# A change to a kernel

A Trainium2 kernel in Tile for eight cores. Each change is traced through the code before it is run; then its result is given, and at the end why.

## The inputs

From the reference program:

~~~python
kernel_name = 'mk_macaron_d2_jaxref_r8_38b5b1'
~~~

The reference program's inputs, by name, type and shape, before any split over the cores:

~~~text
L0_attn_x: bfloat16 [8, 256, 128]
L0_attn_w_q: bfloat16 [128, 128]
L0_attn_w_k: bfloat16 [128, 128]
L0_attn_w_v: bfloat16 [128, 128]
L0_attn_w_o: bfloat16 [128, 128]
L0_ffn_W_in: bfloat16 [128, 128]
L0_ffn_in_norm_w: bfloat16 [128]
L0_ffn_Wr: bfloat16 [8, 128]
L0_ffn_expert_bias: bfloat16 [8]
L0_ffn_Wg: bfloat16 [8, 512, 128]
L0_ffn_Wu: bfloat16 [8, 512, 128]
L0_ffn_Wd: bfloat16 [8, 128, 512]
L0_ffn_enorm_w: bfloat16 [8, 128]
L0_ffn_out_norm_w: bfloat16 [128]
L0_ffn_W_out: bfloat16 [128, 128]
L1_attn_W_uv: bfloat16 [128, 256]
L1_attn_W_o: bfloat16 [128, 128]
L1_attn_rpe_in_w: bfloat16 [1, 32]
L1_attn_rpe_hid_w: bfloat16 [3, 32, 32]
L1_attn_rpe_ln_g: bfloat16 [3, 32]
L1_attn_rpe_ln_b: bfloat16 [3, 32]
L1_attn_rpe_out_w: bfloat16 [32, 128]
L1_attn_decay_gamma: bfloat16 [128]
L1_ffn_W_r: bfloat16 [128, 128]
L1_ffn_W_k: bfloat16 [128, 128]
L1_ffn_W_v: bfloat16 [128, 128]
L1_ffn_mu_r: bfloat16 [128]
L1_ffn_mu_k: bfloat16 [128]
~~~

## The kernel

This version passes the check below.

~~~python
import numpy as np
import ml_dtypes
import concourse.bass as bass
from concourse import mybir
F32 = mybir.dt.float32
BF = mybir.dt.bfloat16
I32 = mybir.dt.int32
U32 = mybir.dt.uint32
ALU = mybir.AluOpType
ACT = mybir.ActivationFunctionType
AX = mybir.AxisListType
LN_EPS = 1e-5
RMS_EPS = float(np.finfo(np.float32).eps)
SCALE = 8 ** -0.5
V_SCALE, SUM_MIN, SUM_MAX = 2.0 ** -20, 1e-33, 1e31
def input_shard_spec():
    return {"L0_attn_x": (("core_a", "core_b", "hbm"), None, None)}
def _consts():
    n = np.arange(256)[:, None].astype(np.float64)
    f = np.arange(256)[None, :] + 0.5
    th = 2 * np.pi * n * f / 512
    C, S = np.cos(th), np.sin(th)
    fwd = np.concatenate([C, -S], axis=1)
    inv = np.concatenate([C, -S], axis=1).T / 256.0
    bf = ml_dtypes.bfloat16
    fwd = fwd.reshape(128, 1024)
    inv = inv.reshape(4, 128, 128, 2).transpose(1, 0, 3, 2).reshape(128, 1024)
    big = np.concatenate([fwd, inv], axis=1).astype(bf)
    p = np.arange(128)
    ncol = np.stack([2 * p, 2 * p + 1], axis=1)
    mask = np.stack([((p % 32) // 8 == j) for j in range(4)], axis=1)
    iota8 = np.tile(np.arange(8), (128, 1))
    f32c = np.concatenate([ncol, mask, iota8], axis=1).astype(np.float32)
    return big, f32c
def kernel(tc, ins, outs):
    nc = tc.nc
    out = outs[0]
    bigc, f32c = _consts()
    bigc_d = nc.inline_tensor(bigc, name="bigc")
    f32c_d = nc.inline_tensor(f32c, name="f32c")
    V, A, G, T, S = nc.vector, nc.scalar, nc.gpsimd, nc.tensor, nc.sync
    with tc.sbuf_pool(name="w", bufs=1) as wp, tc.sbuf_pool(name="sm", bufs=2) as sm, \
            tc.sbuf_pool(name="act", bufs=3) as ap_, tc.psum_pool(name="ps", bufs=4) as pp:
        def ps(shape, dt=F32, tag="g"):
            return pp.tile(shape, dt, name="ps_" + tag, tag=tag, bufs={"g": 2, "u": 3, "y": 2, "o": 1}[tag])
        x = wp.tile([128, 2, 128], F32, name="x")
        xb = wp.tile([128, 2, 128], BF, name="xb")
        S.dma_start(out=xb[:], in_=ins["L0_attn_x"][0].rearrange("(p c) d -> p c d", c=2))
        cf = wp.tile([128, f32c.shape[1]], F32, name="cf")
        cb = wp.tile([128, bigc.shape[1]], BF, name="cb")
        w_n = wp.tile([128, 9, 128], BF, name="w_n")
        wr_n = wp.tile([8, 128], BF, name="wr_n")
        rows = wp.tile([8, 128], BF, name="rows")
        ncol, mask, iota8 = cf[:, 0:2], cf[:, 2:6], cf[:, 6:14]
        Fwd = cb[:, 0:1024].rearrange("p (c f) -> p c f", c=2)
        Inv = cb[:, 1024:2048].rearrange("p (t n) -> p t n", t=4)
        A.dma_start(out=w_n[:, 0, :], in_=ins["L0_ffn_W_in"][:, :])
        A.dma_start(out=cf[:], in_=f32c_d[:, :])
        tc.keep_in_program_order(A.preload_act_table(ACT.Silu))
        idf_t = wp.tile([128, 128], F32, name="idf")
        idb_t = wp.tile([128, 128], BF, name="idb")
        idf, idb = idf_t[:], idb_t[:]
        G.memset(idf, 0.0)
        G.affine_select(out=idf, in_=idf, compare_op=ALU.not_equal, fill=1.0, base=0, pattern=[[-1, 128]],
                        channel_multiplier=1)
        V.tensor_copy(idb, idf)
        ebias = wp.tile([128, 8], BF, name="ebias")
        hidb = wp.tile([32, 3, 32], BF, name="hidb")
        outw = wp.tile([32, 128], BF, name="outw")
        lngb = wp.tile([128, 6, 32], BF, name="lngb")
        winb = wp.tile([128, 1, 32], BF, name="winb")
        gmr = wp.tile([1, 128], BF, name="gmr")
        for o_, i_ in ((rows[0:1, :], ins["L0_ffn_in_norm_w"][None, :]),
                       (wr_n[:], ins["L0_ffn_Wr"][:, :]),
                       (ebias[:], ins["L0_ffn_expert_bias"][:].partition_broadcast(128)),
                       (winb[:], ins["L1_attn_rpe_in_w"][:, :].partition_broadcast(128)),
                       (lngb[:, 0:3, :], ins["L1_attn_rpe_ln_g"][:, :].partition_broadcast(128)),
                       (lngb[:, 3:6, :], ins["L1_attn_rpe_ln_b"][:, :].partition_broadcast(128)),
                       (hidb[:], ins["L1_attn_rpe_hid_w"].rearrange("l f o -> f l o")),
                       (outw[:], ins["L1_attn_rpe_out_w"][:, :]),
                       (gmr[:], ins["L1_attn_decay_gamma"][None, :])):
            G.dma_start(out=o_, in_=i_)
        gT, uT, dT = [], [], []
        enw = wp.tile([128, 8, 128], BF, name="enw")
        for e in range(4):
            g_ = wp.tile([128, 8, 128], BF, name=f"wgT{e}")
            u_ = wp.tile([128, 8, 128], BF, name=f"wuT{e}")
            d_ = wp.tile([128, 4, 256], BF, name=f"wdT{e}")
            for t_, nme in ((g_, "L0_ffn_Wg"), (u_, "L0_ffn_Wu")):
                S.dma_start_transpose(t_[:].rearrange("p c f -> p (c f)"),
                                      ins[nme][2 * e:2 * e + 2].rearrange("e f d -> (e f) d"))
            S.dma_start_transpose(d_[:], ins["L0_ffn_Wd"][2 * e:2 * e + 2].rearrange("e d f -> (e d) f"))
            gT.append(g_); uT.append(u_); dT.append(d_)
            if e == 0:
                S.dma_start(out=enw[:], in_=ins["L0_ffn_enorm_w"][:, :].partition_broadcast(128))
        for i, nme in enumerate(["L0_ffn_out_norm_w", "L1_ffn_mu_r", "L1_ffn_mu_k"]):
            S.dma_start(out=rows[1 + i:2 + i, :], in_=ins[nme][None, :])
        S.dma_start(out=cb[:, 0:2048], in_=bigc_d[:, 0:2048])
        for i, nme in enumerate(["L0_ffn_W_out", "L0_attn_w_q", "L0_attn_w_k", "L0_attn_w_v", "L0_attn_w_o",
                                 "L1_ffn_W_r", "L1_ffn_W_k", "L1_ffn_W_v"]):
            S.dma_start(out=w_n[:, 1 + i, :], in_=ins[nme][:, :])
        wuv = wp.tile([128, 256], BF, name="wuv")
        S.dma_start(out=wuv[:], in_=ins["L1_attn_W_uv"][:, :])
        wo1 = wp.tile([128, 128], BF, name="wo1")
        S.dma_start(out=wo1[:], in_=ins["L1_attn_W_o"][:, :])
        mhalf = wp.tile([128, 64], F32, name="mhalf")
        G.memset(mhalf[:], -0.5)
        onesd = wp.tile([128, 2], BF, name="onesd")
        G.memset(onesd[:], 1.0 / 128)
        V.tensor_copy(x[:], xb[:])
        wst = sm.tile([128, 6], F32, name="wst")
        wmv = sm.tile([128, 2], F32, name="wmv")
        wic = sm.tile([128, 128], F32, name="wic")
        V.bn_stats(wst[:], w_n[:, 0, :])
        V.bn_aggr(wmv[:], wst[:])
        V.tensor_scalar(wic[:], w_n[:, 0, :], wmv[:, 0:1], None, ALU.subtract)
        wip = ps([128, 128], tag="g")
        T.transpose(wip[:], wic[:], idf)
        w_inT = wp.tile([128, 128], F32, name="w_inT")
        A.copy(w_inT[:], wip[:])
        pwr = ps([128, 16], BF, "g")
        T.transpose(pwr[:, 0:8], wr_n[:], idb[0:8, 0:8])
        wrT = wp.tile([128, 8], F32, name="wrT")
        A.copy(wrT[:], pwr[:, 0:8])
        T.transpose(pwr[:, 8:9], rows[0:1, :], idb[0:1, 0:1])
        cols = wp.tile([128, 4], F32, name="cols")
        gmc = wp.tile([128, 1], F32, name="gmc")
        T.transpose(pwr[:, 10:11], gmr[:], idb[0:1, 0:1])
        inwc = wp.tile([128, 1], F32, name="inwc")
        A.copy(inwc[:], pwr[:, 8:9])
        A.copy(gmc[:], pwr[:, 10:11])
        inw = inwc[:]
        onw, mur, muk = (cols[:, i:i + 1] for i in range(1, 4))
        onwh = wp.tile([128, 1], F32, name="onwh")
        mur1 = wp.tile([128, 2], F32, name="mur1")
        W = {}
        def tr4(g0, names, tag):
            tp = ps([128, 4, 128], BF, tag)
            wt = wp.tile([128, 4, 128], BF, name="wt%d" % g0)
            for i in range(4):
                T.transpose(tp[:, i, :], w_n[:, g0 + i, :], idb)
            V.tensor_copy(wt[:], tp[:])
            for i in range(4):
                W[names[i]] = wt[:, i, :]
        def scaled(src, sc, nme):
            o = wp.tile([128, 128], BF, name=nme)
            V.tensor_scalar_mul(o[:], src, sc)
            W[nme] = o[:]
        def weights_a():
            tr4(1, ("w_outT", "wqT", "wkT", "wvT"), "g")
            pc = ps([128, 8], BF, "g")
            T.transpose(pc[:, 0:4], rows[0:4, :], idb[0:4, 0:4])
            V.tensor_copy(cols[:], pc[:, 0:4])
            V.tensor_scalar_mul(onwh[:], onw, 0.5)
            scaled(W["w_outT"], onwh[:], "w_outS")
        def weights_b():
            tr4(5, ("woT", "wr", "wk", "wv"), "y")
            V.tensor_scalar(mur1[:], cols[:, 2:4], -1.0, 1.0, ALU.mult, ALU.add)
            scaled(W["wr"], mur, "wrA"), scaled(W["wr"], mur1[:, 0:1], "wrB")
            scaled(W["wk"], muk, "wkA"), scaled(W["wk"], mur1[:, 1:2], "wkB")
            scaled(W["wv"], 0.25, "wvR")
            cj = wp.tile([128, 128], BF, name="cj")
            V.tensor_scalar_add(cj[:], idb, -1.0 / 128)
            wp_ = ps([128, 128], tag="y")
            T.matmul(wp_[:], cj[:], wuv[:, 128:256], start=True, stop=True)
            wvc = wp.tile([128, 128], BF, name="wvc")
            V.tensor_copy(wvc[:], wp_[:])
            W["wvc"] = wvc[:]
        def rsqrt(o, i, eps):
            shp = list(o.shape)
            V.tensor_scalar_add(o, i, eps)
            n = int(np.prod(shp[1:]))
            e_ = mhalf[:, 0:n]
            if len(shp) == 3:
                e_ = e_.rearrange("p (a b) -> p a b", a=shp[1])
            return G.tensor_tensor(o, o, e_, ALU.pow)
        Tr2 = wp.tile([128, 4, 128], F32, name="Tr2")
        TiN = wp.tile([128, 4, 128], F32, name="TiN")
        def position_kernel():
            def silu2(o, src, shape):
                th = sm.tile(shape, F32, name="th_rpe%d" % shape[0])
                A.activation(th[:], src, ACT.Tanh, scale=0.5)
                V.scalar_tensor_tensor(o, th[:], 1.0, src, ALU.add, ALU.mult)
            def normed(h, i):
                st = sm.tile([128, 2, 6], F32, name="st_r")
                mv = sm.tile([128, 2, 2], F32, name="mv_r")
                rs = sm.tile([128, 2], F32, name="rs_r")
                hn = sm.tile([128, 2, 32], F32, name="hn_r")
                hb = sm.tile([128, 2, 32], BF, name="hb_r")
                for c in range(2):
                    V.bn_stats(st[:, c, :], h[:, c, :])
                for c in range(2):
                    V.bn_aggr(mv[:, c, :], st[:, c, :])
                rsqrt(rs[:], mv[:, :, 1], 4 * LN_EPS)
                for c in range(2):
                    V.tensor_scalar(hn[:, c, :], h[:, c, :], mv[:, c, 0:1], rs[:, c:c + 1], ALU.subtract, ALU.mult)
                V.tensor_mul(hn[:], hn[:], lngb[:, i:i + 1, :].to_broadcast([128, 2, 32]))
                V.tensor_add(hb[:], hn[:], lngb[:, 3 + i:4 + i, :].to_broadcast([128, 2, 32]))
                return hb
            gp = wp.tile([128, 256], F32, name="gp")
            g2 = wp.tile([128, 8], F32, name="g2")
            A.activation(g2[:, 0:1], gmc[:], ACT.Tanh, scale=0.5)
            V.tensor_scalar(g2[:, 0:1], g2[:, 0:1], 0.005, 0.995, ALU.mult, ALU.add)
            G.memset(gp[:, 0:1], 1.0)
            for k in range(8):
                w_ = 1 << k
                V.tensor_scalar_mul(gp[:, w_:2 * w_], gp[:, 0:w_], g2[:, k:k + 1])
                if k < 7:
                    V.tensor_mul(g2[:, k + 1:k + 2], g2[:, k:k + 1], g2[:, k:k + 1])
            h0 = sm.tile([128, 2, 32], F32, name="h0_rpe")
            for c in range(2):
                V.tensor_scalar_mul(h0[:, c, :], winb[:, 0, :], ncol[:, c:c + 1])
            h = sm.tile([128, 2, 32], F32, name="h_rpe")
            silu2(h[:], h0[:], [128, 2, 32])
            hb = normed(h, 0)
            yield
            for i in range(3):
                hp = ps([32, 2, 128], BF, "y")
                for c in range(2):
                    T.transpose(hp[:, c, :], hb[:, c, :], idb)
                hT = sm.tile([32, 2, 128], BF, name="hT_r")
                V.tensor_copy(hT[:], hp[:])
                yield
                if i < 2:
                    op = ps([128, 2, 32], tag="y")
                    for c in range(2):
                        T.matmul(op[:, c, :], hT[:, c, :], hidb[:, i, :], start=True, stop=True)
                    h = sm.tile([128, 2, 32], F32, name="h_rpe")
                    silu2(h[:], op[:], [128, 2, 32])
                    hb = normed(h, i + 1)
                else:
                    op = ps([32, 2, 128], tag="g")
                    T.matmul(op[:], hidb[:, i, :], hT[:], start=True, stop=True)
                    h = sm.tile([32, 2, 128], BF, name="h3_rpe")
                    silu2(h[:], op[:], [32, 2, 128])
                yield
            tp = ps([128, 256], tag="g")
            T.matmul(tp[:], outw[:], h[:], start=True, stop=True)
            td = sm.tile([128, 256], BF, name="td")
            V.scalar_tensor_tensor(td[:].rearrange("d (c p) -> d c p", c=2), tp[:].rearrange("d (c p) -> d c p", c=2),
                                   0.5, gp[:].rearrange("d (p c) -> d c p", c=2), ALU.mult, ALU.mult)
            yield
            tq = ps([128, 2, 128], BF, "g")
            for c in range(2):
                T.transpose(tq[:, c, :], td[:, 128 * c:128 * c + 128], idb)
            tdec = sm.tile([128, 2, 128], BF, name="tdec")
            V.tensor_copy(tdec[:], tq[:])
            yield
            tf = ps([128, 4, 128], tag="g")
            for t in range(4):
                for c in range(2):
                    T.matmul(tf[:, t, :], Fwd[:, c, 128 * t:128 * t + 128], tdec[:, c, :], start=c == 0, stop=c == 1)
            A.copy(Tr2[:, 0:2, :], tf[:, 0:2, :])
            A.mul(TiN[:, 0:2, :], tf[:, 2:4, :], -1.0)
            A.copy(TiN[:, 2:4, :], tf[:, 2:4, :])
            G.tensor_copy(Tr2[:, 2:4, :], Tr2[:, 0:2, :])
        def layernorm_T(x, dt, hold=False, ret_rstd=False):
            st = sm.tile([128, 2, 6], F32, name="st")
            mv = sm.tile([128, 2, 2], F32, name="mv")
            rstd = sm.tile([128, 2], F32, name="rstd")
            z = sm.tile([128, 2, 128], dt, name="z" + dt.name)
            for c in range(2):
                V.bn_stats(st[:, c, :], x[:, c, :])
                V.bn_aggr(mv[:, c, :], st[:, c, :])
            last = rsqrt(rstd[:], mv[:, :, 1], LN_EPS)
            if hold:
                tc.hold_ready_signals([list(range(8))], behind=last.ins)
            p_ = ps([128, 2, 128], dt, "y")
            for c in range(2):
                V.tensor_scalar(z[:, c, :], x[:, c, :], mv[:, c, 0:1], rstd[:, c:c + 1], ALU.subtract, ALU.mult)
                T.transpose(p_[:, c, :], z[:, c, :], idf if dt == F32 else idb)
            return (p_, rstd) if ret_rstd else p_
        def new_x():
            return sm.tile([128, 2, 128], F32, name="xr")
        def moe(x, xb_in=None, hook=None):
            st = sm.tile([128, 2, 6], F32, name="st")
            mv = sm.tile([128, 2, 2], F32, name="mv")
            ve = sm.tile([128, 2], F32, name="ve")
            if xb_in is None:
                xp = ps([128, 2, 128])
            else:
                xp = ps([128, 2, 128], BF)
            zT = sm.tile([128, 2, 128], F32, name="zTf")
            for c in range(2):
                T.transpose(xp[:, c, :], (x if xb_in is None else xb_in)[:, c, :], idf if xb_in is None else idb)
            A.copy(zT[:], xp[:])
            for c in range(2):
                V.bn_stats(st[:, c, :], x[:, c, :])
                V.bn_aggr(mv[:, c, :], st[:, c, :])
            V.tensor_scalar(ve[:], mv[:, :, 1], LN_EPS, RMS_EPS, ALU.add, ALU.mult)
            ri = sm.tile([128, 2], F32, name="ri")
            hs = sm.tile([128, 2, 128], F32, name="hs")
            sq = sm.tile([128, 2, 128], BF, name="sqh")
            hT = sm.tile([128, 256], BF, name="hT")
            hTf = sm.tile([128, 256], F32, name="hTf")
            hps = [ps([128, 128], tag="u") for _ in range(2)]
            for c in range(2):
                T.matmul(hps[c][:], zT[:, c, :], w_inT[:], start=True, stop=True)
                A.activation(sq[:, c, :], hps[c][:], ACT.Square, scale=128 ** -0.5, accum_out=ri[:, c:c + 1])
            G.tensor_add(ri[:], ri[:], ve[:])
            G.tensor_tensor(ri[:], ri[:], mhalf[:, 0:2], ALU.pow)
            hts = [ps([128, 128], tag="y") for _ in range(2)]
            for c in range(2):
                V.tensor_scalar_mul(hs[:, c, :], hps[c][:], ri[:, c:c + 1])
                T.transpose(hts[c][:], hs[:, c, :], idf)
            V.tensor_scalar_mul(hT[:, 0:128], hts[0][:], inw)
            A.mul(hT[:, 128:256], hts[1][:], inw)
            V.tensor_scalar_mul(hTf[:, 128:256], hts[1][:], inw)
            A.mul(hTf[:, 0:128], hts[0][:], inw)
            gt = sm.tile([128, 2, 8], F32, name="gt")
            def router():
                lp = ps([128, 2, 8])
                for c in range(2):
                    T.matmul(lp[:, c, :], hTf[:, 128 * c:128 * c + 128], wrT[:], start=True, stop=True)
                lg = sm.tile([128, 2, 8], F32, name="lg")
                lb = sm.tile([128, 2, 8], F32, name="lb")
                V.tensor_copy(lg[:], lp[:])
                G.tensor_add(lb[:], lg[:], ebias[:, None, :].to_broadcast([128, 2, 8]))
                m8 = sm.tile([128, 2, 8], F32, name="m8")
                ix = sm.tile([128, 2, 8], U32, name="ix")
                ixf = sm.tile([128, 2, 8], F32, name="ixf")
                for c in range(2):
                    V.max(m8[:, c, :], lb[:, c, :])
                    V.max_index(ix[:, c, :], m8[:, c, :], lb[:, c, :])
                G.tensor_copy(ixf[:], ix[:])
                o1 = sm.tile([128, 2, 8], F32, name="o1")
                o2 = sm.tile([128, 2, 8], F32, name="o2")
                D = sm.tile([128, 2, 8], F32, name="D")
                M = sm.tile([128, 2, 8], F32, name="M")
                io = iota8[:, None, :].to_broadcast([128, 2, 8])
                V.tensor_tensor(o1[:], io, ixf[:, :, 0:1].to_broadcast([128, 2, 8]), ALU.is_equal)
                V.tensor_tensor(o2[:], io, ixf[:, :, 1:2].to_broadcast([128, 2, 8]), ALU.is_equal)
                G.tensor_sub(D[:], o1[:], o2[:])
                G.tensor_add(M[:], o1[:], o2[:])
                dl = sm.tile([128, 2, 8], F32, name="dl")
                G.tensor_mul(dl[:], D[:], lg[:])
                ds = sm.tile([128, 2], F32, name="ds")
                V.reduce_sum(ds[:], dl[:], AX.X)
                A.activation(ds[:], ds[:], ACT.Tanh, scale=0.5)
                G.tensor_mul(gt[:], D[:], ds[:, :, None].to_broadcast([128, 2, 8]))
                G.tensor_add(gt[:], gt[:], M[:])
                G.tensor_scalar_mul(gt[:], gt[:], 0.5)
            ot = ps([128, 256], tag="o")
            ss = sm.tile([128, 8, 2], F32, name="ss")
            act, yps, tmps = {}, {}, {}
            def gate_up(e, hf):
                gp = ps([128, 2, 256])
                up = ps([128, 2, 256], tag="u")
                for w, o in ((gT, gp), (uT, up)):
                    for j in range(2):
                        T.matmul(o[:, j, :], w[e // 2][:, 4 * (e % 2) + 2 * hf + j, :], hT[:], start=True, stop=True)
                return gp, up
            def silu_mul(e, hf, gp, up):
                sg = ap_.tile([128, 2, 256], BF, name="sg")
                A.activation(sg[:], gp[:], ACT.Silu)
                V.tensor_mul(act[e][:, 2 * hf:2 * hf + 2, :], sg[:], up[:])
            def down(e):
                yps[e] = yp = ps([128, 2, 128], tag="y")
                for c in range(2):
                    for k in range(4):
                        T.matmul(yp[:, c, :], act[e][:, k, 128 * c:128 * c + 128],
                                 dT[e // 2][:, k, 128 * (e % 2):128 * (e % 2) + 128], start=k == 0, stop=k == 3)
            def squares(e):
                for c in range(2):
                    junk = ap_.tile([128, 128], BF, name="junk")
                    A.activation(junk[:], yps[e][:, c, :], ACT.Square, scale=128 ** -0.5, accum_out=ss[:, e, c:c + 1])
            def scales(e):
                sc = ap_.tile([128, 2], F32, name="sc")
                rsqrt(sc[:], ss[:, e, :], RMS_EPS)
                G.tensor_mul(sc[:], sc[:], gt[:, :, e])
                return sc
            def weighted(e, sc):
                tmps[e] = []
                for c in range(2):
                    tmp = ap_.tile([128, 128], BF, name="tmp%d" % c)
                    V.scalar_tensor_tensor(tmp[:], yps[e][:, c, :], sc[:, c:c + 1], enw[:, e, :], ALU.mult, ALU.mult)
                    tmps[e].append(tmp)
            def combine(e):
                for c in range(2):
                    T.matmul(ot[:, 128 * c:128 * c + 128], tmps[e][c][:], idb, start=(e == 0 and c == 0),
                             stop=(e == 7 and c == 1), skip_group_check=True)
            scs = {}
            with tc.manual_schedule(engines={mybir.EngineType.PE, mybir.EngineType.Activation, mybir.EngineType.DVE}):
                for e in range(8):
                    act[e] = ap_.tile([128, 4, 256], BF, name="a")
                    gu0 = gate_up(e, 0)
                    silu_mul(e, 0, *gu0)
                    if e == 0:
                        router()
                    if e >= 2:
                        weighted(e - 2, scs[e - 2])
                    if e >= 1:
                        down(e - 1)
                        squares(e - 1)
                        scs[e - 1] = scales(e - 1)
                    gu1 = gate_up(e, 1)
                    silu_mul(e, 1, *gu1)
                    if e >= 2:
                        combine(e - 2)
                    if hook is not None:
                        hook(e)
                down(7)
                squares(7)
                scs[7] = scales(7)
                weighted(6, scs[6])
                combine(6)
                weighted(7, scs[7])
                combine(7)
            oT = sm.tile([128, 256], BF, name="oT")
            so = sm.tile([128, 256], BF, name="so")
            fp = ps([128, 2, 129], tag="y")
            xn = new_x()
            r = sm.tile([128, 2], F32, name="r_o")
            V.tensor_copy(oT[:], ot[:])
            V.tensor_mul(so[:], oT[:], oT[:])
            for c in range(2):
                cs = slice(128 * c, 128 * c + 128)
                T.matmul(fp[:, c, 128:129], so[:, cs], onesd[:, 0:1], start=True, stop=True)
            for c in range(2):
                cs = slice(128 * c, 128 * c + 128)
                T.matmul(fp[:, c, 0:128], oT[:, cs], W["w_outS"], start=True, stop=True)
            rsqrt(r[:], fp[:, :, 128], RMS_EPS)
            for c in range(2):
                V.scalar_tensor_tensor(xn[:, c, :], fp[:, c, 0:128], r[:, c:c + 1], x[:, c, :], ALU.mult, ALU.add)
            return xn
        def attention(x):
            zp = layernorm_T(x, BF)
            zT = sm.tile([128, 256], BF, name="zT")
            V.tensor_copy(zT[:], zp[:].rearrange("p c t -> p (c t)"))
            kp = ps([128, 256], tag="g")
            qp = ps([128, 256], tag="g")
            vp = ps([128, 2, 128], tag="u")
            T.matmul(kp[:], W["wkT"], zT[:], start=True, stop=True)
            T.matmul(qp[:], W["wqT"], zT[:], start=True, stop=True)
            for c in range(2):
                T.matmul(vp[:, c, :], zT[:, 128 * c:128 * c + 128], W["wvT"], start=True, stop=True)
            qT = sm.tile([128, 256], BF, name="qT")
            kT = sm.tile([128, 256], BF, name="kT")
            kM = sm.tile([128, 4, 256], BF, name="kM")
            va = sm.tile([128, 2, 16, 9], BF, name="va")
            G.memset(va[:], V_SCALE)
            A.copy(qT[:], qp[:])
            V.tensor_scalar_mul(kM[:, 0, :], kp[:], mask[:, 0:1])
            V.tensor_copy(kT[:], kp[:])
            for j in range(1, 4):
                V.tensor_scalar_mul(kM[:, j, :], kT[:], mask[:, j:j + 1])
            V.tensor_scalar_mul(va[:, :, :, 0:8], vp[:].rearrange("p c (h d) -> p c h d", h=16), V_SCALE)
            xn = wp.tile([128, 2, 128], F32, name="x_at")
            def project(o):
                cat = sm.tile([128, 2, 128], BF, name="cat")
                rc = sm.tile([128, 2, 16], F32, name="rc")
                cp2 = ps([128, 2, 128], BF, "y")
                cT = sm.tile([128, 256], BF, name="cT")
                fp = ps([128, 2, 128], tag="y")
                V.reciprocal(rc[:], o[:, :, :, 8])
                V.tensor_mul(cat[:].rearrange("p c (h d) -> p c h d", h=16), o[:, :, :, 0:8],
                             rc[:, :, :, None].to_broadcast([128, 2, 16, 8]))
                for c in range(2):
                    T.transpose(cp2[:, c, :], cat[:, c, :], idb)
                V.tensor_copy(cT[:], cp2[:].rearrange("p c t -> p (c t)"))
                for c in range(2):
                    T.matmul(fp[:, c, :], cT[:, 128 * c:128 * c + 128], W["woT"], start=True, stop=True)
                V.tensor_add(xn[:], fp[:], x[:])
            P = wp.tile([128, 16, 2, 256], BF, name="P")
            op = ps([128, 2, 16, 9], tag="o")
            def scores(i):
                sp = [ps([128, 2, 256], tag="gu"[i % 2]) for _ in range(2)]
                j = i // 2
                for kc in range(2):
                    for k in range(2):
                        g = 2 * (i % 2) + k
                        gs = slice(32 * g, 32 * g + 32)
                        T.matmul(sp[k][:, kc, :], kM[gs, j, 128 * kc:128 * kc + 128], qT[gs, :],
                                 start=True, stop=True, tile_position=(32 * g, 0))
                return sp
            next(pk)
            order = tc.manual_schedule(engines={mybir.EngineType.PE, mybir.EngineType.Activation,
                                                 mybir.EngineType.DVE})
            order.__enter__()
            nxt = scores(0)
            for i in range(8):
                sp, nxt = nxt, (scores(i + 1) if i < 7 else None)
                for k in range(2):
                    hh = 4 * (2 * (i % 2) + k) + i // 2
                    A.activation(P[:, hh, :, :], sp[k][:], ACT.Exp, scale=SCALE)
                    for qc in range(2):
                        for kc in range(2):
                            T.matmul(op[:, qc, hh, :], P[:, hh, kc, 128 * qc:128 * qc + 128], va[:, kc, hh, :],
                                     start=kc == 0, stop=kc == 1)
                if i == 0:
                    weights_b()
                if i in (1, 2, 4, 5, 7):
                    next(pk)
            order.__exit__(None, None, None)
            sums = sm.tile([128, 32], F32, name="sums")
            ok = sm.tile([128, 32], F32, name="ok")
            okb = sm.tile([128, 32], BF, name="okb")
            cnt = sm.tile([1, 1], F32, name="cnt")
            bad = sm.tile([1, 1], I32, name="bad")
            V.tensor_copy(sums[:].rearrange("p (c h) -> p c h", c=2), op[:, :, :, 8])
            okl = sm.tile([128, 32], F32, name="okl")
            G.tensor_scalar(ok[:], sums[:], SUM_MAX, None, ALU.is_le)
            G.tensor_scalar(okl[:], sums[:], SUM_MIN, None, ALU.is_ge)
            G.tensor_mul(okb[:], ok[:], okl[:])
            cnt_p = ps([1, 32], tag="g")
            T.matmul(cnt_p[:], onesd[:, 0:1], okb[:], start=True, stop=True)
            V.reduce_sum(cnt[:], cnt_p[:], AX.X)
            V.tensor_scalar(bad[:], cnt[:], 31.999, None, ALU.is_lt)
            project(op)
            tc.keep_in_program_order(A.preload_act_table(ACT.Silu))
            flag = nc.values_load(bad[0:1, 0:1], min_val=0, max_val=1)
            with tc.If(flag > 0):
                o2 = wp.tile([128, 2, 16, 9], F32, name="o_exact")
                mx = wp.tile([128, 2, 16], F32, name="mx")
                nm = wp.tile([128, 2, 16], BF, name="nm")
                nmT = wp.tile([128, 2, 128], BF, name="nmT")
                G.memset(nmT[:], 0.0)
                oq = ps([128, 2, 16, 9], tag="o")
                nT = ps([16, 2, 128], BF, "g")
                sx = [ps([128, 2, 256], tag="y") for _ in range(2)]
                sem = {k: tc.alloc_semaphore("fb_" + k) for k in ("pe", "dve", "act")}
                n = dict(pe=0, dve=0, act=0)
                def tick(k, ins):
                    n[k] += 1
                    ins.then_inc(sem[k], 1)
                with tc.tile_critical(name="exact_softmax"):
                    for i in range(16):
                        g, qc, j2 = i // 4, (i // 2) % 2, i % 2
                        gs = slice(32 * g, 32 * g + 32)
                        if i >= 2:
                            T.wait_ge(sem["dve"], i - 1)
                        tick("pe", T.matmul(sx[i % 2][:], qT[gs, 128 * qc:128 * qc + 128],
                                            kM[gs, 2 * j2:2 * j2 + 2, :], start=True, stop=True,
                                            tile_position=(32 * g, 0)))
                        V.wait_ge(sem["pe"], i + 1)
                        tick("dve", V.reduce_max(mx[:, qc, 4 * g + 2 * j2:4 * g + 2 * j2 + 2], sx[i % 2][:], AX.X))
                    V.wait_ge(sem["dve"], 16)
                    tick("dve", V.tensor_scalar_mul(nm[:], mx[:], -1.0))
                    T.wait_ge(sem["dve"], 17)
                    for qc in range(2):
                        mm = T.transpose(nT[:, qc, :], nm[:, qc, :], idb)
                    tick("pe", mm)
                    V.wait_ge(sem["pe"], n["pe"])
                    tick("dve", V.tensor_copy(nmT[0:16, :, :], nT[:]))
                    T.wait_ge(sem["dve"], 18)
                    A.preload_act_table(ACT.Exp)
                    for hh in range(16):
                        g, j = hh // 4, hh % 4
                        gs = slice(32 * g, 32 * g + 32)
                        sp = sx[hh % 2]
                        if hh >= 2:
                            T.wait_ge(sem["act"], hh - 1)
                        for kc in range(2):
                            T.matmul(sp[:, kc, :], kM[gs, j, 128 * kc:128 * kc + 128], qT[gs, :],
                                     start=kc == 0, stop=False, tile_position=(32 * g, 0), skip_group_check=True)
                        mm = T.matmul(sp[:], idb[:, hh:hh + 1].to_broadcast([128, 128]),
                                      nmT[:].rearrange("h c q -> h (c q)")[:, None, :].to_broadcast([128, 2, 256]),
                                      start=False, stop=True, skip_group_check=True)
                        tick("pe", mm)
                        A.wait_ge(sem["pe"], n["pe"])
                        tick("act", A.activation(P[:, hh, :, :], sp[:], ACT.Exp, scale=SCALE))
                        T.wait_ge(sem["act"], hh + 1)
                        for qc in range(2):
                            for kc in range(2):
                                mm = T.matmul(oq[:, qc, hh, :], P[:, hh, kc, 128 * qc:128 * qc + 128],
                                              va[:, kc, hh, :], start=kc == 0, stop=kc == 1)
                    tick("pe", mm)
                    V.wait_ge(sem["pe"], n["pe"])
                    tick("dve", V.tensor_copy(o2[:], oq[:]))
                    V.wait_ge(sem["dve"], n["dve"])
                    A.preload_act_table(ACT.Silu)
                project(o2)
            return xn
        def rwkv(x, xn, hold=False):
            zp = layernorm_T(x, BF, hold)
            zT = sm.tile([128, 260], BF, name="zTp")
            G.memset(zT[:, 129:130], 0.0)
            V.tensor_copy(zT[:].rearrange("p (c t) -> p c t", c=2)[:, :, 0:128], zp[:])
            cur = (zT[:, 0:128], zT[:, 130:258])
            prv = (zT[:, 129:257], zT[:, 0:128])
            kp = ps([128, 256], tag="u")
            rp = ps([128, 2, 128], tag="u")
            for c in range(2):
                T.matmul(kp[:, 128 * c:128 * c + 128], W["wkA"], cur[c], start=True, stop=False)
                T.matmul(kp[:, 128 * c:128 * c + 128], W["wkB"], prv[c], start=False, stop=True)
            for c in range(2):
                T.matmul(rp[:, c, :], cur[c], W["wrA"], start=True, stop=False)
                T.matmul(rp[:, c, :], prv[c], W["wrB"], start=False, stop=True)
            ka = sm.tile([128, 256], BF, name="ka")
            kr = sm.tile([128, 256], BF, name="kr")
            A.activation(kr[:], kp[:], ACT.Relu)
            V.tensor_mul(ka[:], kr[:], kr[:])
            th = sm.tile([128, 2, 128], F32, name="th")
            A.activation(th[:], rp[:], ACT.Tanh, scale=0.5)
            vp = ps([128, 2, 128])
            for c in range(2):
                T.matmul(vp[:, c, :], ka[:, 128 * c:128 * c + 128], W["wvR"], start=True, stop=True)
            kv = sm.tile([128, 2, 128], F32, name="kv")
            V.scalar_tensor_tensor(kv[:], th[:], 1.0, vp[:], ALU.add, ALU.mult)
            V.tensor_add(xn[:], kv[:], x[:])
            return xn
        def toeplitz(x):
            xp = ps([128, 2, 128], tag="g")
            xT = sm.tile([128, 256], BF, name="xT")
            for c in range(2):
                T.transpose(xp[:, c, :], x[:, c, :], idf)
            A.copy(xT[:], xp[:].rearrange("p c t -> p (c t)"))
            vp = ps([128, 2, 128], tag="u")
            for c in range(2):
                T.matmul(vp[:, c, :], xT[:, 128 * c:128 * c + 128], W["wvc"], start=True, stop=True)
            zp, rstd = layernorm_T(x, BF, ret_rstd=True)
            v = sm.tile([128, 2, 128], BF, name="v_t")
            for c in range(2):
                A.activation(v[:, c, :], vp[:, c, :], ACT.Silu, scale=rstd[:, c:c + 1])
            zT = sm.tile([128, 256], BF, name="zT")
            V.tensor_copy(zT[:], zp[:].rearrange("p c t -> p (c t)"))
            up = ps([128, 256], tag="g")
            T.matmul(up[:], wuv[:, 0:128], zT[:], start=True, stop=True)
            u = sm.tile([128, 256], F32, name="u_t")
            A.activation(u[:], up[:], ACT.Silu)
            vf = ps([128, 4, 128], tag="u")
            for t in range(4):
                for c in range(2):
                    T.matmul(vf[:, t, :], Fwd[:, c, 128 * t:128 * t + 128], v[:, c, :], start=c == 0, stop=c == 1)
            p1 = sm.tile([128, 4, 128], BF, name="p1")
            p2 = sm.tile([128, 4, 128], BF, name="p2")
            V.tensor_mul(p1[:], vf[:], Tr2[:])
            V.tensor_mul(p2[:, 0:2, :], vf[:, 2:4, :], TiN[:, 0:2, :])
            V.tensor_mul(p2[:, 2:4, :], vf[:, 0:2, :], TiN[:, 2:4, :])
            o = ps([128, 256], tag="u")
            for i, p_ in enumerate((p1, p2)):
                for t in range(4):
                    T.matmul(o[:], p_[:, t, :], Inv[:, t, :], start=(i == 0 and t == 0), stop=(i == 1 and t == 3))
            uo = sm.tile([128, 256], BF, name="uo")
            V.tensor_mul(uo[:], u[:], o[:])
            fp = ps([128, 2, 128], tag="y")
            xn = new_x()
            for c in range(2):
                T.matmul(fp[:, c, :], uo[:, 128 * c:128 * c + 128], wo1[:], start=True, stop=True)
            V.tensor_add(xn[:], fp[:], x[:])
            return xn
        pk = position_kernel()
        def hook1(e):
            if e == 6:
                weights_a()
        def hook2(e):
            if 1 <= e <= 4:
                next(pk, None)
        x = moe(x, xb_in=xb, hook=hook1)
        tc.keep_in_program_order(A.preload_act_table(ACT.Exp))
        x = attention(x)
        x = moe(x, hook=hook2)
        x = rwkv(x, new_x(), hold=True)
        x = toeplitz(x)
        fin = wp.tile([128, 2, 128], BF, name="fin")
        rwkv(x, fin)
        every = wp.tile([128, 8, 256], BF, name="every")
        with tc.collective(replica_groups=[list(range(8))], shared_outs=[every[:]], sems=1) as cc:
            (recv,) = cc.sems
            cc.remote_dma_broadcast_einops(every[:], fin[:].rearrange("p c d -> p (c d)"), remote_sem=recv,
                                           repeat="R p f -> S p R f")
            cc.wait_inc(recv, 16, acquire=[every[:]])
        S.dma_start(out=out[:, :, :].rearrange("r (p c) d -> p r c d", c=2),
                    in_=every[:].rearrange("p r (c d) -> p r c d", c=2))
~~~

## The check

Each version is built for the chip and then run in the instruction-level simulator with its race detector on. The run must end, and the outputs must be finite and agree with the reference within bounds. A version can fail by a data race, a semaphore race, a deadlock, NaN or inf, wrong values, a read of memory that it has not written, or a refusal by the build. The simulator fills memory that was never written with NaN and refuses most reads of bytes that still belong to an earlier tile. Tile gives a tile its slot at its first write; tiles of one tag take their slots in the order in which the code first writes them, while other ready work may be reordered; a deadlock over slots is found when the kernel is built.

## Change 1, to the kernel above

~~~diff
--- before.py
+++ after.py
@@ -315,6 +315,7 @@
                 lg = sm.tile([128, 2, 8], F32, name="lg")
                 lb = sm.tile([128, 2, 8], F32, name="lb")
                 V.tensor_copy(lg[:], lp[:])
+                yield
                 G.tensor_add(lb[:], lg[:], ebias[:, None, :].to_broadcast([128, 2, 8]))
                 m8 = sm.tile([128, 2, 8], F32, name="m8")
                 ix = sm.tile([128, 2, 8], U32, name="ix")
@@ -323,6 +324,7 @@
                     V.max(m8[:, c, :], lb[:, c, :])
                     V.max_index(ix[:, c, :], m8[:, c, :], lb[:, c, :])
                 G.tensor_copy(ixf[:], ix[:])
+                yield
                 o1 = sm.tile([128, 2, 8], F32, name="o1")
                 o2 = sm.tile([128, 2, 8], F32, name="o2")
                 D = sm.tile([128, 2, 8], F32, name="D")
@@ -334,15 +336,17 @@
                 G.tensor_add(M[:], o1[:], o2[:])
                 dl = sm.tile([128, 2, 8], F32, name="dl")
                 G.tensor_mul(dl[:], D[:], lg[:])
+                yield
                 ds = sm.tile([128, 2], F32, name="ds")
                 V.reduce_sum(ds[:], dl[:], AX.X)
                 A.activation(ds[:], ds[:], ACT.Tanh, scale=0.5)
                 G.tensor_mul(gt[:], D[:], ds[:, :, None].to_broadcast([128, 2, 8]))
                 G.tensor_add(gt[:], gt[:], M[:])
                 G.tensor_scalar_mul(gt[:], gt[:], 0.5)
+                yield
             ot = ps([128, 256], tag="o")
             ss = sm.tile([128, 8, 2], F32, name="ss")
-            act, yps, tmps = {}, {}, {}
+            act, yps = {}, {}
             def gate_up(e, hf):
                 gp = ps([128, 2, 256])
                 up = ps([128, 2, 256], tag="u")
@@ -365,47 +369,49 @@
                     junk = ap_.tile([128, 128], BF, name="junk")
                     A.activation(junk[:], yps[e][:, c, :], ACT.Square, scale=128 ** -0.5, accum_out=ss[:, e, c:c + 1])
             def scales(e):
-                sc = ap_.tile([128, 2], F32, name="sc")
-                rsqrt(sc[:], ss[:, e, :], RMS_EPS)
-                G.tensor_mul(sc[:], sc[:], gt[:, :, e])
-                return sc
-            def weighted(e, sc):
-                tmps[e] = []
-                for c in range(2):
-                    tmp = ap_.tile([128, 128], BF, name="tmp%d" % c)
-                    V.scalar_tensor_tensor(tmp[:], yps[e][:, c, :], sc[:, c:c + 1], enw[:, e, :], ALU.mult, ALU.mult)
-                    tmps[e].append(tmp)
+                rs = ap_.tile([128, 2], F32, name="rs")
+                G.scalar_tensor_tensor(rs[:], ss[:, e, :], RMS_EPS, mhalf[:, 0:2], ALU.add, ALU.pow)
+                dgs[e] = dg = ap_.tile([128, 2, 128], BF, name="dg")
+                for c in range(2):
+                    G.tensor_scalar(dg[:, c, :], idb, rs[:, c:c + 1], gt[:, c, e:e + 1], ALU.mult, ALU.mult)
+            def weighted(e):
+                yws[e] = yw = ap_.tile([128, 2, 128], BF, name="yw")
+                V.tensor_mul(yw[:], yps[e][:], enw[:, e:e + 1, :].to_broadcast([128, 2, 128]))
             def combine(e):
                 for c in range(2):
-                    T.matmul(ot[:, 128 * c:128 * c + 128], tmps[e][c][:], idb, start=(e == 0 and c == 0),
+                    T.matmul(ot[:, 128 * c:128 * c + 128], yws[e][:, c, :], dgs[e][:, c, :], start=(e == 0 and c == 0),
                              stop=(e == 7 and c == 1), skip_group_check=True)
-            scs = {}
+            dgs, yws = {}, {}
+            rt = router()
             with tc.manual_schedule(engines={mybir.EngineType.PE, mybir.EngineType.Activation, mybir.EngineType.DVE}):
                 for e in range(8):
                     act[e] = ap_.tile([128, 4, 256], BF, name="a")
                     gu0 = gate_up(e, 0)
+                    if e == 0:
+                        next(rt)
+                    gu1 = gate_up(e, 1)
                     silu_mul(e, 0, *gu0)
-                    if e == 0:
-                        router()
-                    if e >= 2:
-                        weighted(e - 2, scs[e - 2])
+                    if e < 2:
+                        next(rt)
                     if e >= 1:
                         down(e - 1)
+                    if e >= 3:
+                        combine(e - 3)
+                    silu_mul(e, 1, *gu1)
+                    if e == 0:
+                        next(rt)
+                    if e >= 1:
                         squares(e - 1)
-                        scs[e - 1] = scales(e - 1)
-                    gu1 = gate_up(e, 1)
-                    silu_mul(e, 1, *gu1)
-                    if e >= 2:
-                        combine(e - 2)
+                        scales(e - 1)
+                        weighted(e - 1)
                     if hook is not None:
                         hook(e)
                 down(7)
                 squares(7)
-                scs[7] = scales(7)
-                weighted(6, scs[6])
-                combine(6)
-                weighted(7, scs[7])
-                combine(7)
+                scales(7)
+                weighted(7)
+                for e in (5, 6, 7):
+                    combine(e)
             oT = sm.tile([128, 256], BF, name="oT")
             so = sm.tile([128, 256], BF, name="so")
             fp = ps([128, 2, 129], tag="y")
~~~

### Trace

1. The hunks in order.
 - Router: four `yield` lines make `router()` a generator. It touches tiles `lp` (tag "g"), `lg`, `lb`, `m8`, `ix`, `ixf`, `o1`, `o2`, `D`, `M`, `dl`, `ds` and `gt`.
 - `act, yps = {}, {}` drops `tmps`.
 - `scales(e)` now makes `rs` [128,2] F32 and `dg` [128,2,128] BF on G, from `ss`, `mhalf`, `idb` and `gt`.
 - `weighted(e)` makes `yw` [128,2,128] BF on V from `yps[e]` and `enw`.
 - `combine(e)` multiplies `yws[e]` by `dgs[e]` into `ot`.
 - The loop: `gate_up(e, 1)` moves ahead of `silu_mul(e, 0)`, `combine` lags by three, the router is stepped by `next(rt)`, and the tail is rewritten.

2. Does the generator run to its end, and is it exhausted early? The four yields give four segments, each closed by a yield. The calls are: e=0 after `gate_up(0,0)`, e=0 under `if e < 2`, e=0 after `silu_mul(0,1)`, and e=1 under `if e < 2`. That is four calls, so no StopIteration arises. Segment 4 contains every write of `gt`, and it is emitted at e=1 before `scales(0)`, the first reader of `gt`, in the same trip. Each call of `moe` makes its own `rt = router()`, so the second `moe` starts anew.

3. Names. `dgs, yws = {}, {}` is bound after the functions that use it but before the loop calls them; closures look it up then. `tmps` and `scs` have no remaining use. `mhalf`, `idb` and `enw` are filled before, by `G.memset(mhalf[:], -0.5)`, `V.tensor_copy(idb, idf)` and the DMA into `enw`.

4. Tag "g", two slots, first trip. The order of first writes is `xp`, gp(0,0), `lp`, gp(0,1). `xp` is released by `A.copy(zT[:], xp[:])`, before the loop. Then gp(0,0) holds one slot and `lp` the other. gp(0,1) can take the slot of `lp`, whose only reader is `V.tensor_copy(lg[:], lp[:])`, emitted in segment 1, before gp(0,1). On DVE nothing of the loop precedes that copy, and it waits only for the `lp` matmuls, ahead on PE. No cycle.

5. Tag "g", trip e=4. gp(4,0) and gp(4,1) need the slots of trip 3's gate tiles or of the hook's tile. Those are read by `silu_mul(3,0)`, `silu_mul(3,1)`, or by the V and A lines inside `next(pk)`, all emitted earlier on their queues. In trip 4 both gate tiles are read before the hook writes `tf`. With `hook1` at e=6, `tr4` and `pc` likewise come after both reads of trip 6.

6. Which segments does `hook2` run? Attention takes one `next(pk)` plus five, so six. Segments 7 to 10 fall to e=1..4: `op` in "g", `tp`, `tq`, `tf`. None uses "y", and each one's evacuation sits in the same segment. The order against the loop remains at trip end.

7. Tag "u", three slots. `hps[0]`, `hps[1]`, up(0,0), up(0,1): the fourth takes the slot of `hps[0]`, released by `V.tensor_scalar_mul(hs...)` before the loop. Trip e needs two new slots while up(e-1,0) and up(e-1,1) might still be held; their readers, the `V.tensor_mul` in `silu_mul(e-1,0)` and in `silu_mul(e-1,1)`, are earlier in DVE order and depend on PE work already ahead. It closes.

8. Tag "y", two slots. `down(0)` at e=1 and `down(1)` at e=2 take slots after `hts`, read before the loop. `down(2)` at e=3 needs yps[0], read by `squares(0)` and `weighted(0)` at e=1. `down(7)` needs yps[5], read at e=6. The later `fp` needs yps[6], read at e=7. Combine does not hold these PSUM tiles.

9. SBUF pool `ap_`, bufs=3. dg[0] and yw[0] are written at e=1, dg[1] at e=2, dg[2] at e=3 and dg[3] at e=4. dg[3] needs the slot of dg[0], read by `combine(0)` at e=3. At e=7, `combine(4)` is emitted before `scales(6)`; dg[6] needs dg[3], combined at e=6. In the tail, dg[7] needs dg[4], combined at e=7, while 5, 6 and 7 are live, exactly three. `act[e]` needs act[e-3], read by `down(e-3)` at trip e-2. No slot waits on later code.

10. Do the combines cover everything? e=3..7 give combine(0..4), then `for e in (5, 6, 7)`. Eight experts, in order. `start` is set once, at (0, c=0). The PSUM page of the Trainium skill says that this clears the bits of the whole bank over the quadrants written, so (0, c=1) without start overwrites its columns, and later ones add. No other start falls in the bank, as `ot` is alone in tag "o".

11. Arithmetic. `matmul` gives lhsT.T @ rhs: out[d, t] = Σ over s of yw[s,d]·dg[s,t], with dg diagonal, so yps·enw·rs·gt at token t. The old product was tmp.T @ I, the same value. `rs` = (ss + RMS_EPS) raised to -0.5, matching `rsqrt`. The largest rs is about 2900, finite, so off-diagonals are 0 and not NaN. The diagonal and `yw` are each rounded to BF, against one rounding before: a second error of about 2^-9 per term, accumulated in fp32. This is small beside the existing bf16 steps, and the router's own arithmetic is unchanged.

12. Legality. `V.tensor_mul(yw, yps, enw broadcast)` has one PSUM input and an SBUF output, legal by the PSUM page. G's new lines read `ss`, `mhalf`, `idb`, `rs`, `gt`, all SBUF. The two pointer scalars in `G.tensor_scalar` are both F32 [128,1]. `G.scalar_tensor_tensor` with pow: pow already runs on G through `tensor_tensor`; whether the three-operand form is accepted on G the Trainium skill does not say. That remains an open risk for the build. Matmul operands are both BF.

13. Ordering across engines. The V steps of segments 2 to 4 wait on G (`lb`, `ixf`, `dl`), and those G steps wait only on earlier V steps. The tanh on ACT waits for `reduce_sum`, ahead on DVE. `rs` is read by the next G instruction; Tile tracks it. The same-partition share keeps it on the same Q7 core as well. PE's `combine(e-3)` waits on G's dg from two trips back, and G waits on `squares`, emitted earlier. No loop of waits.

14. Space. `sc`, `tmp0` and `tmp1` go (about 520 B × 3) and `rs`, `dg` and `yw` come (about 1032 B × 3): growth near 1.5 KiB, small.

15. Weighing: no fault was found. The riskiest new access is `combine` reading dg and yw three trips late with three slots; it is closed by `if e >= 3: combine(e - 3)` standing before `scales(e - 1)`. What doubt remains lies in the G form of `scalar_tensor_tensor` and, less, in the extra rounding. The forecast is a pass.

Verdict before the run: it passes the check (chance of passing: 84 in 100).

### Result

The version was refused by the build.

~~~text
ValueError: I-335: Engine Pool is invalid for TensorScalarPtr instruction. Must be DVE. A scalar_tensor_tensor runs only on the Vector engine (DVE), and the compiler refuses the program. Use nc.vector.scalar_tensor_tensor
~~~

## Trying a fix

The message refuses a `TensorScalarPtr` instruction on engine Pool and names `scalar_tensor_tensor` as an operation that runs only on the Vector engine. Only one printed line issues it through `G`: `G.scalar_tensor_tensor(rs[:], ss[:, e, :], RMS_EPS, mhalf[:, 0:2], ALU.add, ALU.pow)` in `scales(e)`. The change set it off by fusing the add and the pow. Step 12 left this form open but did not decide it. Every other `scalar_tensor_tensor` is on `V`. A repair has to give (ss + RMS_EPS) ** -0.5 without that form. Splitting it into a Pool `tensor_scalar` with an immediate and a Pool `tensor_tensor` pow uses forms the passing kernel already has, and keeps the scale chain off DVE as the change intends. Moving the fused form to DVE would undo that and try pow there.

~~~diff
--- before.py
+++ after.py
@@ -371,5 +371,6 @@
             def scales(e):
                 rs = ap_.tile([128, 2], F32, name="rs")
-                G.scalar_tensor_tensor(rs[:], ss[:, e, :], RMS_EPS, mhalf[:, 0:2], ALU.add, ALU.pow)
+                G.tensor_scalar(rs[:], ss[:, e, :], RMS_EPS, None, ALU.add)
+                G.tensor_tensor(rs[:], rs[:], mhalf[:, 0:2], ALU.pow)
                 dgs[e] = dg = ap_.tile([128, 2, 128], BF, name="dg")
                 for c in range(2):
~~~

Both replacement forms already run on Pool in the passing kernel, as `G.tensor_scalar(ok[:], ...)` and as the pow on `ri`, so the refused instruction is gone. The values stay the same, no tile is added, and Tile orders the write of `rs` before its reads. The main remaining risk is that the refusal hid a second one: the `dg` line uses two pointer scalars on Pool, a form with no precedent in the kernel. The extra bf16 rounding weighs less. Chance of passing: 85 in 100.

The patched version passed the check.

The patched version passes, which confirms that the split add and pow build on Pool and that nothing else in the change fails the check; it was not run on a chip. The patch cures the fault: the refused instruction is gone and the values are unchanged. It gives up the fused single instruction, with one more Pool instruction per expert, and keeps the rest of the change. The pass also settles the forecast's doubt about the `dg` line.

## Why change 1 failed

The deciding rule comes from the build's message: this instruction form belongs to the Vector engine. The choice of engine is enough for the refusal; slots, shapes and timing play no part. Before the change, `scales` was protected by `rsqrt`, which keeps the add and the pow as two instructions. The `dg` line, with two pointer scalars, stays on Pool in the patched version, so the limit shown is not on pointer scalars.

On a chip. The build refuses this version, so no program exists and nothing reaches a chip.

The trace in hindsight. Step 12 reached the right line and left it as an open risk, and step 15 then forecast a pass. What went unchecked was the instruction form: step 12 noted that "pow already runs on G through `tensor_tensor`", which shows that Pool takes the ALU operation, not that it takes a three-operand instruction.

The printed kernel gave a strong hint, though not proof. Every `scalar_tensor_tensor` in it is issued from `V`, in `silu2`, `position_kernel`, `weighted`, the end of `moe` and `rwkv`. The change brought in the first such call on `G`, so this doubt deserved far more weight than a chance of 84 left it.

The deciding recounts hold: four router segments for four `next(rt)` calls (step 2), six `next(pk)` in attention and four in `hook2` (step 6), `dg` and `yw` in three slots (step 9), and growth of 1536 bytes (step 14). The patched version keeps those parts.

Two statements are inexact, without effect on the result. Step 15 has `combine` read `dg` and `yw` "three trips late", but `combine(e - 3)` in trip e reads tiles that trip e-2 wrote, as step 13 says of `dg`. Step 10 calls `ot` "alone in tag "o"", but `op` and `oq` in `attention` carry that tag too; its one slot holds one tile at a time, so no other start falls in the bank while `ot` is live.

To carry over. When a change moves or fuses work onto another engine, check that the engine accepts that instruction form, not only the ALU operation and operand memory; `scalar_tensor_tensor` is refused on Pool although `tensor_tensor` with `ALU.pow` is accepted there.
